# A change to a kernel

A Trainium2 kernel in raw Bass. Each change is traced through the code before it is run; then its result is given, and at the end why.

## The inputs

From the reference program:

~~~python
kernel_name = 'mk_vit_tower_cls_d1_tok_img4096_r4_869221'
~~~

The reference program's inputs, by name, type and shape:

~~~text
x: float32 [32, 128, 64, 2]
cls_tok: float32 [1, 1, 1024]
L0_tok_log_dt: float32 [128]
L0_tok_B: float32 [128, 64, 2]
L0_tok_inv_A_real: float32 [128, 64]
L0_tok_A_imag: float32 [128, 64]
L0_attn_Wq: float32 [1024, 1024]
L0_attn_Wk: float32 [256, 1024]
L0_attn_Wv: float32 [256, 1024]
L0_attn_Wo: float32 [1024, 1024]
L0_ffn_w: float32 [1024, 1024]
L0_ffn_b: float32 [1024]
~~~

## The kernel

This version passes the check below. Parts that the changes do not touch are left out, as marked.

~~~python
from contextlib import ExitStack
from dataclasses import dataclass
import math
from typing import Any
import numpy as np
import concourse.bass as bass
from concourse import mybir
F32 = mybir.dt.float32
F32R = mybir.dt.float32r
BF16 = mybir.dt.bfloat16
I32 = mybir.dt.int32
ALU = mybir.AluOpType
ACT = mybir.ActivationFunctionType
AX = mybir.AxisListType
P = 128
NB = 32
NH = 128
NS = 64
L = 1024
JB = 8
PB = L // JB
HEADS, HKV, DH = 32, 8, 32
GQ = HEADS // HKV
HALVES = HEADS // 16
EC = L // P
# ... lines 26 to 28 left out
BK = 512
MAGIC = 12582912.0
# ... lines 31 to 33 left out
CP, CH = 16, 8
NCP = NH // CP
SLOTS = 2 * JB + 2
C_ID, C_MASK = 0, P
# ... lines 38 to 42 left out
C_IOTA, C_SWAP, C_QT = 0, PB, PB + P
C_MIX = PB + P + 8
C_ALL = C_KEEP + C_MIX
# ... lines 46 to 83 left out
def exists(tile, count):
    return not fixed(tile) or 0 <= number(tile) < count
def has_rows(tile):
    return not fixed(tile) or -1 <= number(tile) < NB
def last_rows(tile):
    return at(tile, -1)
def at_least(eng, sem, value):
    if isinstance(value, int) and value <= 0:
        return
# ... lines 93 to 99 stand in the diff
    ("xin", 8192, (NB, NS, 2), F32), ("kb", 12288, (CP, PB), F32), ("sn", 14336, (CP, PB), F32),
    ("m1", 16384, (2, CH, JB, NB), F32), ("m2", 20480, (2, CH, JB, NB), F32),
    ("eb", 24576, (3, CP, PB), F32), ("rates", 30720, (2, NH), F32),
    ("warm", 30976, (2 * PB,), F32), ("warm_r", 31232, (2 * PB,), F32R),
    ("dup", 44096, (SLOTS, NS, 2), F32), ("wj", 46400, (2, JB - 1, NS), F32), ("mag", 47296, (JB - 1, NS), F32),
    ("gr", 48192, (JB, NS), F32), ("gi", 48704, (JB, NS), F32), ("wk", 49216, (2, JB - 1, NS), F32),
    ("tw", 50112, (JB - 1, NS), F32), ("bin", 50560, (NS, 2), F32), ("aim", 50688, (NS,), F32),
    ("ex_x", 50752, (NS + 1,), F32), ("ex_k", 50824, (NS + 1,), F32), ("ex_r", 50896, (NS + 1,), F32),
# ... lines 108 to 114 stand in the diff
RAW = (("cls_sb", 28736, (L,), F32),
       ("raw2", 31808, (4, L), F32), ("raw1", 35904, (4, L), F32), ("raw0", 40000, (4, L), F32))
W_PREP = (("w_raw", 36928, (4, L), F32), ("wq", 50496, (2, L), BF16))
ATTENTION = (
    ("xT_hi", 24576, (2, EC, P + 2), F32R), ("xT_lo", 26656, (2, EC, P + 2), F32R),
    ("hbuf", 28736, (2, L), F32), ("xn", 30784, (L,), F32), ("sm", 31808, (2, GQ, P), F32),
    ("qT", 32832, (HALVES, GQ, P), F32), ("kT", 33856, (2, HALVES, P), F32), ("v_sb", 34368, (2, KV), F32),
    ("pr", 34880, (4, GQ, P), F32), ("pT", 36928, (HALVES, 4, GQ * P), F32), ("ctxo", 41024, (HALVES, GQ * P), F32),
    ("ra", 42048, (BK,), F32), ("rb", 42560, (BK,), F32), ("rsq", 43072, (BK,), F32), ("rsk", 43584, (KV,), F32),
    ("c_end", 43840, (EC, P), F32), ("q_end", 44864, (L,), F32), ("k_end", 45888, (KV,), F32),
    ("v_end", 46144, (KV,), F32), ("wq8", 46400, (EC, L), BF16))
WO_RAW = (("wo_raw", 0, (EC, L), F32),)
FFN = (
# ... lines 128 to 136 left out
def overlaid(nc, ctx, *layouts):
    tensors = {}
    for i, layout in enumerate(layouts):
        with ExitStack() as placed:
            end = 0
            for name, first, shape, dtype in layout:
                assert first >= end and first % 8 == 0, name
                if first > end:
                    placed.enter_context(nc.sbuf_tensor(f"gap{i}_{end}", [P, first - end], F32))
                tensors[name] = placed.enter_context(nc.sbuf_tensor(name, [P] + list(shape), dtype))
                end = first + -(-columns(shape, dtype) // 8) * 8
                assert end <= ARENA, name
    ctx.enter_context(nc.sbuf_tensor("arena", [P, ARENA], F32))
    return tensors
def overlaid_banks(nc, ctx, *layouts):
# ... lines 152 to 156 left out
    ctx.enter_context(nc.psum_tensor("banks", [P, 8, BK], F32))
# ... lines 158 to 165 left out
def exponential(nc, v, link, o, n):
    x, k, r, p, ib = o["x"], o["k"], o["r"], o["p"], o["ib"]
    link(nc.vector.tensor_scalar(x[:, 0:n], x[:, 0:n], -87.0, 88.0, ALU.max, ALU.min))
    link(nc.vector.tensor_scalar(k[:, 0:n], x[:, 0:n], 1.4426950408889634, MAGIC, ALU.mult, ALU.add))
    link(nc.vector.tensor_scalar(k[:, 0:n], k[:, 0:n], -MAGIC, None, ALU.add))
    link(nc.vector.scalar_tensor_tensor(r[:, 0:n], k[:, 0:n], -0.693359375, x[:, 0:n], ALU.mult, ALU.add))
    link(nc.vector.scalar_tensor_tensor(r[:, 0:n], k[:, 0:n], 2.12194440e-4, r[:, 0:n], ALU.mult, ALU.add))
    link(nc.vector.tensor_scalar(p[:, 0:n], r[:, 0:n], 1.0 / 5040.0, None, ALU.mult))
    for f in (720.0, 120.0, 24.0, 6.0, 2.0, 1.0):
        link(nc.vector.scalar_tensor_tensor(p[:, 0:n], p[:, 0:n], 1.0 / f, r[:, 0:n], ALU.add, ALU.mult))
    link(nc.vector.tensor_scalar(ib[:, 0:n], k[:, 0:n], 127.0, 8388608.0, ALU.add, ALU.mult))
    link(nc.vector.tensor_scalar(p[:, 0:n], p[:, 0:n], 1.0, None, ALU.add))
    link(nc.vector.tensor_tensor(x[:, 0:n], p[:, 0:n], ib[:, 0:n].bitcast(F32), ALU.mult))
def mix_stage(nc, ctx, x, log_dt, B, inv_A, A_im, consts, h_dram, sbuf, psum, cst, ident_b, half_c, rows_stored,
              products, rows_out, load_next):
    OUT_BANKS = 4
    S_DECAY, S_TURN = 2 * JB, 2 * JB + 1
    def sem(name):
        return ctx.enter_context(nc.semaphore("mix_" + name))
    def block_of(slot):
        return 2 * (slot % (JB // 2)) + slot // (JB // 2)
    xin, yb, ho = sbuf["xin"], sbuf["yb"], sbuf["ho"]
    c1, c2, m1, m2 = sbuf["c1"], sbuf["c2"], sbuf["m1"], sbuf["m2"]
    dup, wj, mag, kb, sn = sbuf["dup"], sbuf["wj"], sbuf["mag"], sbuf["kb"], sbuf["sn"]
    gr, gi, wk, tw, eb, rates = sbuf["gr"], sbuf["gi"], sbuf["wk"], sbuf["tw"], sbuf["eb"], sbuf["rates"]
    warm, warm_r, bin_, aim = sbuf["warm"], sbuf["warm_r"], sbuf["bin"], sbuf["aim"]
# ... lines 192 to 198 stand in the diff
    iota = cst_mix[:, C_IOTA:C_IOTA + PB]
    quarter = cst_mix[:, C_QT:C_QT + 1]
    swap = cst_mix[:, C_SWAP:C_SWAP + P]
    x_loaded = [sem(f"x_loaded{i}") for i in range(NB // 4)]
    cst_loaded = sem("cst_loaded")
    b_loaded = sem("b_loaded")
    in_loaded = sem("in_loaded")
    small = sem("small")
    warm_set = sem("warm_set")
    for_act = sem("for_act")
    sines = sem("sines")
    turn_in = sem("turn_in")
    turned = sem("turned")
    turned_out = sem("turned_out")
    phases = sem("phases")
    wholes = sem("wholes")
    fracs = sem("fracs")
    mags = sem("mags")
# ... lines 217 to 229 stand in the diff
        sp.dma_start(o["x"][:, 0:NS], inv_A).then_inc(in_loaded, 16)
        sp.dma_start(o["x"][:, NS:NS + 1], log_dt.rearrange("(h a) -> h a", a=1)).then_inc(in_loaded, 16)
        sp.dma_start(aim[:], A_im).then_inc(in_loaded, 16)
        sp.dma_start(cst[:], consts[:, 0:C_KEEP]).then_inc(cst_loaded, 16)
        sp.dma_start(cst_mix[:], consts[:, C_KEEP:C_ALL]).then_inc(cst_loaded, 16)
        for r in range(XR):
            sp.dma_start(xin[:, 4 * r:4 * r + 4], x[4 * r:4 * r + 4].rearrange("c h n r -> h c n r")
                         ).then_inc(x_loaded[r], 16)
        sp.dma_start(bin_[:], B).then_inc(b_loaded, 16)
        load_next(sp)
        for k in range(NCP):
            for half in range(2):
                sp.wait_ge(rows_out, unit(k, half, PAIRS))
                for j in range(JB // 2):
                    h0 = k * CP + half * CH
                    sp.dma_start(h_dram[0:NB, h0:h0 + CH, 2 * j * PB:2 * (j + 1) * PB],
                                 ho[NB * j:NB * j + NB, half, :, :]).then_inc(rows_stored[half], 16)
    def gpsimd(pool):
        nc.gpsimd.memset(warm[:], 0.0).then_inc(warm_set, 1)
        nc.gpsimd.memset(warm_r[:].bitcast(F32), 0.0).then_inc(warm_set, 1)
        nc.gpsimd.memset(half_c[:], -0.5)
        def phase(k):
            at_least(pool, sin_done, k - 1)
            for h in range(CP):
                t = nc.gpsimd.tensor_scalar(yb[:, k % 2, h, :], iota, rates[:, 1, k * CP + h:k * CP + h + 1],
                                            quarter, ALU.mult, ALU.add)
            t.then_inc(phases, 1)
# ... lines 257 to 262 stand in the diff
            fraction(k)
            if k + 1 < NCP:
                phase(k + 1)
    def tensor(pe, between):
        pe.wait_ge(warm_set, 2)
        for j in range(4):
            nc.tensor.matmul(ps[0][32 * j:32 * j + 32, 0:2 * PB], warm[:, 0:32], warm[:], start=True, stop=True)
        for i in range(2):
            for j in range(4):
# ... lines 272 to 278 stand in the diff
                pe.wait_ge(turn_in, 1)
            if kind == "swap":
                pe.wait_ge(turned_out, XR + 1)
            if r >= OUT_BANKS:
                pe.wait_ge(turned_out, r - OUT_BANKS + 1)
            bank = ps[r % OUT_BANKS]
            if kind == "swap":
                hs = NH // XR
                mm = nc.tensor.matmul(bank[:], swap, c1[:, i * hs:(i + 1) * hs, :].rearrange("p h c -> p (h c)"),
                                      start=True, stop=True)
            elif kind == "x":
                for q in range(4):
                    mm = nc.tensor.transpose(bank[:, q * P:(q + 1) * P],
                                             xin[:, 4 * i + q].rearrange("h n r -> h (n r)"), ident)
            else:
                for q, slot in enumerate((S_DECAY, S_TURN)):
# ... lines 295 to 314 stand in the diff
                        for jj in range(2):
                            h = 2 * i + e
                            slots = slice(jj * (JB // 2), (jj + 1) * (JB // 2))
                            cols = slice((2 * e + jj) * PB, (2 * e + jj + 1) * PB)
                            for term in (m1, m2):
                                mm = nc.tensor.matmul(bank[:, cols],
                                                      term[:, half, h, slots].rearrange("p j c -> p (j c)"),
                                                      eb[:, k % 3, half * CH + h, :],
                                                      start=term is m1, stop=term is m2)
                    mm.then_inc(rows_ready, 1)
                    if (k, half) == (NCP - 1, 1):
# ... lines 326 to 333 stand in the diff
                               bank[:].rearrange("p (c h) -> p c h", c=4)).then_inc(turned_out, 1)
            elif kind == "swap":
                hs = NH // XR
                nc.scalar.copy(c2[:, i * hs:(i + 1) * hs, :].rearrange("p h c -> p (h c)"),
                               bank[:]).then_inc(turned_out, 1)
            else:
                nc.scalar.copy(rates[:], bank[:, 0:2 * P].rearrange("p (q h) -> p q h", q=2)).then_inc(turned_out, 1)
        def magnitudes(k, h0, n):
            if h0 == 0:
                at_least(act, rows_ready, 2 * PAIRS * (k - 2))
            for h in range(h0, h0 + n):
                a = nc.scalar.activation(eb[:, k % 3, h, :], iota, ACT.Exp,
                                         scale=rates[:, 0, k * CP + h:k * CP + h + 1])
            if h0 + n == CP:
                a.then_inc(mags, 1)
        def sine(k):
# ... lines 350 to 369 stand in the diff
                if k >= 1:
                    act.wait_ge(rows_stored[half], 16 * JB // 2 * k)
                for i in range(PAIRS):
                    act.wait_ge(rows_ready, unit(k, half, i + 1))
                    nc.scalar.copy(ho[:, half, 2 * i:2 * i + 2, :],
                                   ps[i][:].rearrange("p (e q) -> p e q", e=2)).then_inc(rows_out, 1)
                    if (k, half) == (NCP - 1, 1):
                        between(i)
                    if i < 2 and k + 2 < NCP:
                        magnitudes(k + 2, 8 * half + 4 * i, 4)
                    if half == 0 and i == 2 and k + 1 < NCP:
                        sine(k + 1)
    def vector(v):
        count = [0]
        def link(ins):
            count[0] += 1
            ins.then_inc(small, 1)
            v.wait_ge(small, count[0])
        V = nc.vector
        def powers(k):
            v.wait_ge(mags, k + 1)
# ... lines 391 to 411 stand in the diff
        link(V.scalar_tensor_tensor(ta[:], tb[:], -6.28125, di[:], ALU.mult, ALU.add))
        link(V.scalar_tensor_tensor(ta[:], tb[:], -(2.0 * math.pi - 6.28125), ta[:], ALU.mult, ALU.add))
        link(V.tensor_scalar(turn[:], ta[:], 1.0 / (2.0 * math.pi), None, ALU.mult))
        V.tensor_scalar(ta[:], ta[:], PI_DOWN, -PI_DOWN, ALU.min, ALU.max).then_inc(for_act, 1)
        for q in range(2):
            V.tensor_copy(dup[:, S_DECAY, :, q], dr[:])
            last = V.tensor_copy(dup[:, S_TURN, :, q], turn[:])
        last.then_inc(turn_in, 1)
        for slot in range(1, JB):
            V.tensor_scalar(wj[:, 0, slot - 1, :], turn[:], float(PB * block_of(slot)), 0.25, ALU.mult, ALU.add)
            last = V.tensor_scalar(wj[:, 1, slot - 1, :], turn[:], float(PB * block_of(slot)), None, ALU.mult)
# ... lines 423 to 449 stand in the diff
        V.tensor_tensor(s2[:], tb[:], a, ALU.mult)
        link(V.tensor_tensor(tc[:], tc[:], aim[:], ALU.mult))
        link(V.tensor_tensor(s2[:], s2[:], tc[:], ALU.add))
        V.scalar_tensor_tensor(s1[:], s1[:], 2.0, den[:], ALU.mult, ALU.mult)
        link(V.scalar_tensor_tensor(s2[:], s2[:], -2.0, den[:], ALU.mult, ALU.mult))
        def times(re, im, t, ar, ai, br, bi, between=lambda: None):
            V.tensor_tensor(re, ar, br, ALU.mult)
            link(V.tensor_tensor(t, ai, bi, ALU.mult))
            link(V.tensor_tensor(re, re, t, ALU.subtract))
            between()
# ... lines 460 to 465 stand in the diff
        for q in range(2):
            last = V.tensor_tensor(wj[:, q], wj[:, q], mag[:], ALU.mult)
        link(last)
        many = [P, JB - 1, NS]
        def real_tables():
            V.tensor_copy(dup[:, 0:JB, :, 0], gr[:])
            V.tensor_scalar(dup[:, 0:JB, :, 1], gr[:], -1.0, None, ALU.mult).then_inc(turn_in, 1)
        times(gr[:, 1:JB], gi[:, 1:JB], tw[:], gr[:, 0:1, :].to_broadcast(many), gi[:, 0:1, :].to_broadcast(many),
              wj[:, 0], wj[:, 1], real_tables)
        for q in range(2):
            last = V.tensor_scalar(dup[:, JB:2 * JB, :, q], gi[:], -1.0, None, ALU.mult)
        last.then_inc(turn_in, 1)
        def coefficients(k, half):
            at_least(v, rows_ready, unit(k - 1, half, PAIRS))
            hs = slice(k * CP + half * CH, k * CP + (half + 1) * CH)
            for part, (own, term) in enumerate(((c1, m1), (c2, m2))):
                t = V.tensor_tensor(
                    term[:, half], own[:, hs, :].unsqueeze(2).to_broadcast([P, CH, JB, NB]),
# ... lines 484 to 495 stand in the diff
            if k + 1 < NCP:
                whole(k + 1)
            coefficients(k, 1)
    return Engines(sync, gpsimd, tensor, scalar, vector)
def attention_stage(nc, ctx, cls, h_dram, ctx_dram, tail_dram, ml_dram, v0_dram, scale_dram, sbuf, psum, small_sb, cst,
                    ident_b, half_c, h_stored, products, rows_out, raw_in, load_wo, load_w, shared):
    XROUNDS = EC * P // BK
    STEPS = HKV
    WHOLE = P + 1
    TAIL = (-1, 1)
    def sem(name):
        return ctx.enter_context(nc.semaphore("att_" + name))
    w_hi = [sbuf[f"w_hi{b}"] for b in range(NBLK)]
    w_lo = [sbuf[f"w_lo{b}"] for b in range(NBLK)]
    raw = [sbuf[f"raw{b}"] for b in range(NBLK)]
    ident = cst[:, C_ID:C_ID + P]
    cls_sb, w_raw, wq, wq8 = sbuf["cls_sb"], sbuf["w_raw"], sbuf["wq"], sbuf["wq8"]
    xT_hi, xT_lo, hbuf, xn, sm = sbuf["xT_hi"], sbuf["xT_lo"], sbuf["hbuf"], sbuf["xn"], sbuf["sm"]
    qT, kT, v_sb, pr, pT, ctxo = sbuf["qT"], sbuf["kT"], sbuf["v_sb"], sbuf["pr"], sbuf["pT"], sbuf["ctxo"]
    ra, rb, rsq, rsk, c_end = sbuf["ra"], sbuf["rb"], sbuf["rsq"], sbuf["rsk"], sbuf["c_end"]
    q_end, k_end, v_end = sbuf["q_end"], sbuf["k_end"], sbuf["v_end"]
    ml, ri, st, mv, ve, rstd, gate, wmax, wsc, winv = small_sb
    ps = [psum[f"att_ps{i}"] for i in range(8)]
    S_BANK = ps[0:4]
    PT_BANK = ps[4]
    Y_BANK = ps[5]
# ... lines 522 to 530 left out
    turned = sem("turned")
    hi_done = sem("hi_done")
    lo_done = sem("lo_done")
    ROUNDS = [("w", i) for i in range(2 * EC)] + [("x", i) for i in range(XROUNDS)] + \
             [("w", i) for i in range(2 * EC, NBLK * EC)]
    R_MIX, R_CLS, R_ALL = EC, 2 * EC, len(ROUNDS)
# ... lines 537 to 616 left out
    def sync(sp, load_first, load_scales):
# ... lines 618 to 632 left out
        def load_w_pair(i):
            if i < 2:
                sp.wait_ge(turned, R_CLS)
# ... lines 636 to 666 left out
        sp.dma_start(cls_sb[:], cls.rearrange("a b e -> (a b) e").to_broadcast([P, L])).then_inc(cls_in, 16)
        for half in range(2):
            sp.wait_ge(h_stored[half], 16 * JB // 2 * NCP)
        sp.dma_start(hbuf[0:NB, 1, :], h_dram[0:NB, P - 1, :]).then_inc(h_end_in, 16)
        sp.dma_start(hbuf[NB:P, 1, :], cls.rearrange("a b e -> (a b) e").to_broadcast([P - NB, L])
                     ).then_inc(h_end_in, 16)
        sp.dma_start(h_dram[NB, NB:P], cls.rearrange("a b e -> (a b) e").to_broadcast([P - NB, L])
# ... lines 674 to 676 left out
    def gpsimd(pool):
# ... lines 678 to 681 left out
        def rope_sum(t, blk):
# ... lines 683 to 693 left out
            G.tensor_tensor(dst, ra[rows, 0:cols], rb[rows, 0:cols], ALU.add).then_inc(rope_ready, 1)
        def normalise_p(b, g):
            n = STEPS * number(b) + g
            pool.wait_ge(inverse_ready, n + 1)
            G.tensor_tensor(pr[:, g % 4], pr[:, g % 4], ri[:, g % 2, :].unsqueeze(2).to_broadcast([P, GQ, P]),
# ... lines 699 to 704 left out
        def quantise_w(u):
            pool.wait_ge(w_rounded, u + 1)
            at_least(pool, w_turned, u - 1)
            G.tensor_scalar(wq[:, u % 2, :], w_raw[:, u % 4, :], -MAGIC, None, ALU.add).then_inc(quantised, 1)
# ... lines 709 to 735 left out
    def pe_round(pe, r):
        kind, i = ROUNDS[r]
        if r == 0:
            pe.wait_ge(products, 2 * NCP)
# ... lines 740 to 744 left out
        if kind == "x" and i == 0:
            pe.wait_ge(cls_xn_ready, 1)
        if kind == "w" and i % EC == 0:
            pe.wait_ge(raw_in[i // EC], 32 if i == 0 else 64)
        bank = ps[r % 4 + (4 if r < R_MIX else 0)]
        for q in range(4):
            src = xn[:, (4 * i + q) * P:(4 * i + q + 1) * P] if kind == "x" else \
                raw[i // EC][:, q, (i % EC) * P:(i % EC + 1) * P]
            mm = nc.tensor.transpose(bank[:, q * P:(q + 1) * P], src, ident)
        mm.then_inc(turned, 1)
    def tensor(pe, turn_wo, project_first):
        PARTS = ((xT_hi, w_hi), (xT_hi, w_lo), (xT_lo, w_hi))
        def project(t, n0, n1):
            for n in range(n0, n1):
                blk, r = divmod(n, EC * 3)
                e, part = divmod(r, 3)
# ... lines 761 to 774 left out
                x_part, w_part = PARTS[part]
                tok = 0 if blk == 0 and not last_rows(t) else 1
                mm = nc.tensor.matmul(bank[:], x_part[:, t[1], e, tok:tok + P], w_part[blk][:, e, :],
                                      start=(r == 0), stop=(r == EC * 3 - 1))
                if r == EC * 3 - 1:
                    mm.then_inc(projected, 1)
        def turn_k(t):
# ... lines 782 to 786 left out
            for a in range(HALVES):
                mm = nc.tensor.transpose(Y_BANK[:, a * P:(a + 1) * P], rsk[:, a * P:(a + 1) * P], ident)
            mm.then_inc(k_turned, 1)
        def turn_q(b, half):
# ... lines 791 to 799 left out
            for q in range(GQ):
                mm = nc.tensor.transpose(Y_BANK[:, q * P:(q + 1) * P], rsq[:, q * P:(q + 1) * P], ident)
            mm.then_inc(q_turned, 1)
        def turn_x(n, r):
# ... lines 804 to 807 left out
            for q in range(4):
                mm = nc.tensor.transpose(Y_BANK[:, q * P:(q + 1) * P],
                                         xn[:, (4 * r + q) * P:(4 * r + q + 1) * P], ident)
            mm.then_inc(x_turned, 1)
        def turn_w(u):
# ... lines 813 to 821 left out
            for i in range(EC):
                mm = nc.tensor.transpose(bank[:, i * P:(i + 1) * P], wq[:, u % 2, i * P:(i + 1) * P], ident_b[:])
            mm.then_inc(w_turned, 1)
        def scores(b, half):
# ... lines 826 to 830 left out
            for q in range(GQ):
                for j in range(4):
                    rows = slice(DH * j, DH * (j + 1))
                    mm = nc.tensor.matmul(S_BANK[j][:, q * P:(q + 1) * P], qT[rows, half, q, :],
                                          kT[rows, b[1], half, :], start=True, stop=True)
            mm.then_inc(scored, 1)
        def turn_p(b, g):
# ... lines 838 to 840 left out
            for q in range(GQ):
                mm = nc.tensor.transpose(PT_BANK[:, q * P:(q + 1) * P], pr[:, g % 4, q, :], ident)
            mm.then_inc(p_turned, 1)
        def weigh(b, half):
# ... lines 845 to 854 left out
            for j in range(4):
                g = 4 * half + j
                for q in range(GQ):
                    mm = nc.tensor.matmul(Y_BANK[DH * q:DH * (q + 1), j * P:(j + 1) * P],
                                          v_sb[:, b[1], g * DH:(g + 1) * DH],
                                          pT[:, half, j, q * P:(q + 1) * P], start=True, stop=True)
            mm.then_inc(weighed, 1)
# ... lines 862 to 905 left out
    def act_round(act, r):
        kind, i = ROUNDS[r]
        if r == 0:
            act.wait_ge(products, 2 * NCP)
        act.wait_ge(turned, r + 1)
        bank = ps[r % 4 + (4 if r < R_MIX else 0)]
        if kind == "x":
            nc.scalar.copy(xT_hi[:, :, 4 * i:4 * i + 4, 0],
                           bank[:].rearrange("p (c k) -> p c k", c=4)[:, :, 0].unsqueeze(1)
                           .to_broadcast([P, 2, 4])).then_inc(hi_done, 1)
# ... lines 916 to 992 left out
    def vector(v, lower_wo, split_first):
        V = nc.vector
        def lower_round(r):
            kind, i = ROUNDS[r]
            v.wait_ge(hi_done, r + 1)
            bank = ps[r % 4 + (4 if r < R_MIX else 0)]
            if kind == "x":
                V.tensor_tensor(xT_lo[:, :, 4 * i:4 * i + 4, 0],
                                bank[:].rearrange("p (c k) -> p c k", c=4)[:, :, 0].unsqueeze(1)
                                .to_broadcast([P, 2, 4]),
                                xT_hi[:, :, 4 * i:4 * i + 4, 0].bitcast(F32), ALU.subtract).then_inc(lo_done, 1)
            else:
                V.tensor_tensor(w_lo[i // EC][:, i % EC, :], bank[:], w_hi[i // EC][:, i % EC, :].bitcast(F32),
                                ALU.subtract).then_inc(lo_done, 1)
        def statistics(n):
# ... lines 1008 to 1018 left out
            V.tensor_scalar(ve[:], mv[:, 1:2], 1e-5, None, ALU.add).then_inc(var_ready, 1)
        def normalise(n):
# ... lines 1021 to 1023 left out
            if last_rows(n):
                v.wait_ge(turned, R_CLS + XROUNDS)
            V.tensor_scalar(xn[:], hbuf[:, n[1], :], mv[:, 0:1], rstd[:], ALU.subtract, ALU.mult
                            ).then_inc(xn_ready, 1)
        def split_x(n, r):
            v.wait_ge(x_hi, 2 * nth(n) + r + 1)
            V.tensor_tensor(xT_lo[:, n[1], 4 * r:4 * r + 4, 1:WHOLE],
                            Y_BANK[:].rearrange("p (c k) -> p c k", c=4),
                            xT_hi[:, n[1], 4 * r:4 * r + 4, 1:WHOLE].bitcast(F32), ALU.subtract
                            ).then_inc(x_lo, 1)
        def rotate(t, blk):
# ... lines 1035 to 1048 left out
            V.tensor_tensor(a, bank, cst[rows, cos:cos + DH].unsqueeze(1).to_broadcast([count, heads, DH]),
                            ALU.mult)
            V.tensor_tensor(b[:, :, 0:hd], bank[:, :, hd:DH],
                            cst[rows, sin:sin + hd].unsqueeze(1).to_broadcast([count, heads, hd]), ALU.mult)
            V.tensor_tensor(b[:, :, hd:DH], bank[:, :, 0:hd],
                            cst[rows, sin + hd:sin + DH].unsqueeze(1).to_broadcast([count, heads, hd]),
# ... lines 1055 to 1064 left out
        def mask(b, g):
# ... lines 1066 to 1068 left out
            V.tensor_tensor(sm[:, g % 2], S_BANK[g % 4][:].rearrange("p (q k) -> p q k", q=GQ),
                            cst[:, C_MASK:C_MASK + P].unsqueeze(1).to_broadcast([P, GQ, P]),
                            ALU.add).then_inc(masked, 1)
# ... lines 1072 to 1078 left out
        def inverse(b, g):
# ... lines 1080 to 1082 left out
            V.reciprocal(ri[:, g % 2, :], ml[:, b[1], 1, heads_of(g)]).then_inc(inverse_ready, 1)
        def round_w(u):
# ... lines 1085 to 1091 left out
            V.reciprocal(winv[:, u:u + 1], wsc[:, u:u + 1]).then_inc(winv_ready, 1)
            v.wait_ge(winv_ready, u + 1)
            V.tensor_scalar(w_raw[:, u % 4, :], w_raw[:, u % 4, :], winv[:, u:u + 1], MAGIC, ALU.mult, ALU.add
# ... lines 1095 to 1132 left out
        def cls_statistics():
# ... lines 1134 to 1139 left out
            V.tensor_scalar(ve[:], mv[:, 1:2], 1e-5, None, ALU.add).then_inc(cls_var_ready, 1)
        for r in range(R_CLS + XROUNDS):
            if r == R_MIX + 4:
                cls_statistics()
            if r == R_MIX + 7:
                v.wait_ge(cls_rstd_ready, 1)
                V.tensor_scalar(xn[:], cls_sb[:], mv[:, 0:1], rstd[:], ALU.subtract, ALU.mult
# ... lines 1147 to 1156 left out
def ffn_stage(nc, ctx, bias, h_dram, ctx_dram, tail_dram, v0_dram, scale_dram, ml_dram, out, sbuf, psum, cst, ident_b, half_c,
# ... lines 1158 to 1161 left out
    def sem(name):
        return ctx.enter_context(nc.semaphore("ffn_" + name))
    wo_raw, wo_hi, wo_lo, wq8 = sbuf["wo_raw"], sbuf["wo_hi"], sbuf["wo_lo"], sbuf["wq8"]
    w_scale, bias_sb, ctx_in = sbuf["w_scale"], sbuf["bias_sb"], sbuf["ctx_in"]
    h_in = [sbuf["h_in0"], sbuf["h_in1"]]
    cT_hi, cT_lo, h1, hb, xn, xr = sbuf["cT_hi"], sbuf["cT_lo"], sbuf["h1"], sbuf["hb"], sbuf["f_xn"], sbuf["xr"]
    ya, yo, xq, xqT = sbuf["ya"], sbuf["yo"], sbuf["xq"], sbuf["xqT"]
    prod, ctx_end, c_end = sbuf["prod"], sbuf["ctx_end"], sbuf["c_end"]
    q_end, k_end, v_end = sbuf["q_end"], sbuf["k_end"], sbuf["v_end"]
    ml_end, s_end, nm_end, e_end, w_end = sbuf["ml_end"], sbuf["s_end"], sbuf["nm_end"], sbuf["e_end"], sbuf["w_end"]
    st, mv, ve, rstd, gate, xm, xs, xi = small_sb
    ident = cst[:, C_ID:C_ID + P]
    C_BANK = [psum["ffn_c0"], psum["ffn_c1"]]
    Y_BANK = [psum["ffn_y0"], psum["ffn_y1"]]
    O_BANK = [psum["ffn_o0"], psum["ffn_o1"]]
# ... lines 1177 to 1251 left out
    def load_scales(sp):
        sp.wait_ge(rope_ready, NBLK * (NB + 1))
        sp.wait_ge(scales_out, 16)
        sp.dma_start(w_scale[:], scale_dram.to_broadcast([P, L])).then_inc(scales_in, 16)
        sp.wait_ge(scored, 2 * NB)
        sp.dma_start(bias_sb[:], bias.rearrange("(a o) -> a o", a=1).to_broadcast([P, L])).then_inc(bias_in, 16)
    def sync(sp):
# ... lines 1259 to 1268 left out
        def body(t):
# ... lines 1270 to 1275 left out
            if at(t, 2):
                sp.wait_ge(v0_out, 16)
                for q in range(GQ):
                    sp.dma_start(tail_dram[NB:P].rearrange("t (g q d) -> t g q d", g=HKV, q=GQ)[:, :, q, :],
                                 v0_dram.rearrange("o (g d) -> o g d", g=HKV).to_broadcast([P - NB, HKV, DH])
# ... lines 1281 to 1291 left out
    def gpsimd(pool):
        def body(t):
            u = number(t)
            if exists(t, NT):
# ... lines 1296 to 1301 left out
                nc.gpsimd.tensor_tensor(hb[:, t[1], :], h1[:, t[1], :], bias_sb[:], ALU.add).then_inc(biased, 1)
            c = shifted(t, -1)
            if exists(c, NT):
# ... lines 1305 to 1307 left out
                nc.gpsimd.tensor_tensor(yo[:, c[1], :], ya[:, c[1], :], hb[:, c[1], :], ALU.add).then_inc(out_ready, 1)
# ... lines 1309 to 1311 left out
    def project(pe, t, n0, n1):
        u = number(t)
        for n in range(n0, n1):
            half, r = divmod(n, PER_HALF)
            e, part = divmod(r, 3)
# ... lines 1317 to 1321 left out
            c_part, w_part = PARTS[part]
            mm = nc.tensor.matmul(O_BANK[half][:], c_part[:, t[1], e, :], w_part[:, e, half * BK:(half + 1) * BK],
                                  start=(r == 0), stop=(r == PER_HALF - 1))
            if r == PER_HALF - 1:
                mm.then_inc(out_proj, 1)
    def turn_wo(pe, r):
        b, f = divmod(r, EC)
# ... lines 1329 to 1333 left out
        for q in range(4):
            mm = nc.tensor.transpose(O_BANK[r % 2][:, q * P:(q + 1) * P],
                                     wo_raw[:, 4 * b + q, f * P:(f + 1) * P], ident)
        mm.then_inc(wo_turned, 1)
# ... lines 1338 to 1343 left out
    def copy_wo(act, r):
        b, f = divmod(r, EC)
        act.wait_ge(wo_turned, r + 1)
        nc.scalar.copy(wo_hi[:, f, b * BK:(b + 1) * BK], O_BANK[r % 2][:]).then_inc(wo_hi_done, 1)
    def lower_wo(v, r):
        b, f = divmod(r, EC)
        v.wait_ge(wo_hi_done, r + 1)
        nc.vector.tensor_tensor(wo_lo[:, f, b * BK:(b + 1) * BK], O_BANK[r % 2][:],
                                wo_hi[:, f, b * BK:(b + 1) * BK].bitcast(F32), ALU.subtract).then_inc(wo_lo_done, 1)
# ... lines 1353 to 1362 left out
    def lower_ctx(v, n, r):
        v.wait_ge(c_hi, 2 * number(n) + r + 1)
        nc.vector.tensor_tensor(cT_lo[:, n[1], 4 * r:4 * r + 4, :].rearrange("p c k -> p (c k)"), turned_ctx(n, r),
                                cT_hi[:, n[1], 4 * r:4 * r + 4, :].rearrange("p c k -> p (c k)").bitcast(F32),
                                ALU.subtract).then_inc(c_lo, 1)
# ... lines 1368 to 1372 left out
    def tensor(pe):
        def turn_last_rows(n, r):
            pe.wait_ge(ctx_loaded[n[1]], 16 * (n[0] + 1))
            for q in range(4):
                mm = nc.tensor.transpose(C_BANK[r][:, q * P:(q + 1) * P],
                                         ctx_in[:, n[1], (4 * r + q) * P:(4 * r + q + 1) * P], ident)
            mm.then_inc(c_turned, 1)
        def turn_c_end():
            pe.wait_ge(ctx_saved, 2 * NB)
            for c in range(EC):
                mm = nc.tensor.transpose(C_BANK[c // 4][:, (c % 4) * P:(c % 4 + 1) * P], c_end[:, c, :], ident)
            mm.then_inc(c_end_turned, 1)
        def turn_xq(c):
# ... lines 1386 to 1388 left out
            for q in range(EC):
                mm = nc.tensor.transpose(psb[:, q * P:(q + 1) * P], xq[:, c[1], q * P:(q + 1) * P], ident_b[:])
            mm.then_inc(xq_turned, 1)
        def dense_layer(c, half):
# ... lines 1393 to 1396 left out
            for e in range(EC):
                mm = nc.tensor.matmul(Y_BANK[half][:], xqT[:, c[1], e, :], wq8[:, e, half * BK:(half + 1) * BK],
                                      start=(e == 0), stop=(e == EC - 1))
            mm.then_inc(dense, 1)
# ... lines 1401 to 1435 left out
    def vector(v):
        V = nc.vector
        def residual(t, half):
# ... lines 1439 to 1444 left out
            V.tensor_tensor(h1[:, t[1], cols], O_BANK[half][:], h_in[t[1]][:, cols], ALU.add).then_inc(resid, 1)
            v.wait_ge(resid, 2 * u + half + 1)
            V.bn_stats(st[:, half, :], h1[:, t[1], cols]).then_inc(stats, 1)
        def variance(t):
# ... lines 1449 to 1453 left out
            V.tensor_scalar(ve[:], mv[:, 1:2], 1e-5, None, ALU.add).then_inc(var_ready, 1)
        def quantise(t):
            u = number(t)
            v.wait_ge(rstd_ready, u + 1)
            V.tensor_scalar(xn[:], h1[:, t[1], :], mv[:, 0:1], rstd[:], ALU.subtract, ALU.mult).then_inc(normed, 1)
# ... lines 1459 to 1463 left out
            V.reciprocal(xi[:], xs[:, t[1], :]).then_inc(inverse_ready, 1)
            v.wait_ge(inverse_ready, u + 1)
            V.tensor_scalar(xr[:], xn[:], xi[:], MAGIC, ALU.mult, ALU.add).then_inc(rounded, 1)
# ... lines 1467 to 1470 left out
            V.tensor_scalar(xq[:, t[1], :], xr[:], -MAGIC, None, ALU.add).then_inc(xq_ready, 1)
# ... lines 1472 to 1482 left out
        def link(ins):
            linked[0] += 1
            ins.then_inc(end_link, 1)
            v.wait_ge(end_link, linked[0])
        def end_scores():
            v.wait_ge(p_turned, 8 * NB)
            link(V.tensor_tensor(prod[R].rearrange("p (a q r) -> p a q r", a=HALVES, q=GQ),
                                 q_end[R].rearrange("p (a q r) -> p a q r", a=HALVES, q=GQ),
                                 k_end[R].rearrange("p (a r) -> p a r", a=HALVES).unsqueeze(2)
                                 .to_broadcast([NB, HALVES, GQ, P]), ALU.mult))
            link(V.tensor_reduce(s_end[R], prod[R].rearrange("p (h d) -> p h d", d=DH), AX.X, ALU.add))
            v.wait_ge(ml_in, 16)
            link(V.scalar_tensor_tensor(nm_end[R], s_end[R], -1.0, ml_end[R, 0], ALU.mult, ALU.min))
            V.tensor_tensor(w_end[R, 0], nm_end[R], ml_end[R, 0], ALU.subtract)
            V.tensor_tensor(w_end[R, 1], nm_end[R], s_end[R], ALU.add).then_inc(end_args, 1)
        def end_weights():
            v.wait_ge(end_exp, 1)
            link(V.tensor_tensor(e_end[R, 0], e_end[R, 0], ml_end[R, 1], ALU.mult))
            link(V.tensor_tensor(s_end[R], e_end[R, 0], e_end[R, 1], ALU.add))
            link(V.reciprocal(s_end[R], s_end[R]))
            link(V.tensor_tensor(w_end[R], e_end[R], s_end[R].unsqueeze(1).to_broadcast([NB, 2, HEADS]), ALU.mult))
            for a in range(HALVES):
                heads = slice(16 * a, 16 * a + 16)
                t = V.tensor_tensor(
                    prod[R, a * BK:(a + 1) * BK].rearrange("p (j q d) -> p j q d", q=GQ, j=4),
                    v_end[R, a * P:(a + 1) * P].rearrange("p (j d) -> p j d", j=4).unsqueeze(2)
                    .to_broadcast([NB, 4, GQ, DH]),
                    w_end[R, 1, heads].rearrange("p (q j) -> p j q", q=GQ).unsqueeze(3)
                    .to_broadcast([NB, 4, GQ, DH]), ALU.mult)
            link(t)
        def end_context():
            v.wait_ge(c_end_turned, 1)
            for a in range(HALVES):
                heads = slice(16 * a, 16 * a + 16)
                t = V.tensor_tensor(
                    ctx_end[R, a * BK:(a + 1) * BK].rearrange("p (j q d) -> p j q d", q=GQ, j=4),
                    C_BANK[a][R].rearrange("p (j q d) -> p j q d", q=GQ, j=4),
                    w_end[R, 0, heads].rearrange("p (q j) -> p j q", q=GQ).unsqueeze(3)
                    .to_broadcast([NB, 4, GQ, DH]), ALU.mult)
            link(t)
            V.tensor_tensor(ctx_end[R], ctx_end[R], prod[R], ALU.add).then_inc(end_ready, 1)
# ... lines 1524 to 1551 left out
def program(nc, x, cls_tok, log_dt, B, inv_A, A_im, Wq, Wk, Wv, Wo, w, bias, consts, out):
    h_dram = nc.dram_tensor("h_rows", (NB + 1, P, L), F32, kind="Internal").ap()
    ctx_dram = nc.dram_tensor("ctx_turned", (NB, P, L), F32, kind="Internal").ap()
    tail_dram = nc.dram_tensor("ctx_last_rows", (P, L), F32, kind="Internal").ap()
    ml_dram = nc.dram_tensor("softmax_last_rows", (NB, 2 * HEADS), F32, kind="Internal").ap()
    v0_dram = nc.dram_tensor("cls_value", (1, KV), F32, kind="Internal").ap()
    scale_dram = nc.dram_tensor("w_scales", (1, L), F32, kind="Internal").ap()
    with ExitStack() as ctx:
        sbuf = overlaid(nc, ctx, MIX, MIX_LOOP, WEIGHTS, RAW, W_PREP, ATTENTION, WO_RAW, FFN)
        psum = overlaid_banks(
            nc, ctx,
            [(f"mix_ps{i}", (BK,), F32) for i in range(4)] + [("mix_g", (2, JB, NH), F32)],
# ... lines 1564 to 1566 left out
        def sb(name, shape, dt=F32):
            return ctx.enter_context(nc.sbuf_tensor(name, [P] + list(shape), dt))
        def sem(name):
            return ctx.enter_context(nc.semaphore(name))
        cst = sb("cst", (C_KEEP,))
        ident_b = sb("ident_b", (P,), BF16)
# ... lines 1573 to 1580 left out
        products = sem("mix_products")
# ... lines 1582 to 1586 left out
        def load_qkv(sp):
            raw0 = sbuf["raw0"]
            sp.dma_start(raw0[:, 0:2, :], Wk.rearrange("(t p) e -> p t e", p=P)).then_inc(raw_in[0], 16)
            sp.dma_start(raw0[:, 2:4, :], Wv.rearrange("(t p) e -> p t e", p=P)).then_inc(raw_in[0], 16)
            for b in range(1, NBLK):
                for j in range(4):
                    sp.dma_start(sbuf[f"raw{b}"][DH * j:DH * (j + 1)],
                                 Wq[(b - 1) * BK + j * P:(b - 1) * BK + (j + 1) * P, :]
                                 .rearrange("(q d) e -> d q e", d=DH)).then_inc(raw_in[b], 16)
        def load_wo(sp):
            for b in range(2):
                sp.dma_start(sbuf["wo_raw"][:, 4 * b:4 * b + 4, :],
# ... lines 1599 to 1609 left out
        with nc.Block() as block:
            @block.sync
            def _(sp):
# ... lines 1613 to 1616 left out
            def _(pool):
# ... lines 1618 to 1621 left out
            def _(pe):
# ... lines 1623 to 1626 left out
            def _(act):
# ... lines 1628 to 1631 left out
            def _(v):
# ... lines 1633 to 1651 left out
~~~

## The check

Each version is built for the chip and then run in the instruction-level simulator with its race detector on. The run must end, and the outputs must be finite and agree with the reference within bounds. A version can fail by a data race, a semaphore race, a deadlock, NaN or inf, wrong values, a read of memory that it has not written, or a refusal by the build. The simulator fills memory that was never written with NaN and refuses most reads of bytes that still belong to an earlier tile. The race detector takes semaphore waits and drains, with what follows from them, as order. Queue order serves between TensorE's matmuls and transposes, except in the row-tile case below; on another engine it does not order a compute instruction's write after an earlier compute instruction's read, whatever the distance. It also counts as data races, when nothing orders them, two engines on one PSUM bank and 32-partition quadrant, reads included; two matmuls from different row tiles of one tiling mode into one bank and quadrant; and two Pool instructions in which different Q7 cores both read or both write the same 16 partitions, the cores being counted from each operand's start partition. A wait on an engine's compute instruction covers its earlier compute instructions. Most reads of SBUF or PSUM bytes last written under another tensor's name are refused, padding included.

## Change 1, to the kernel above

~~~diff
--- before.py
+++ after.py
@@ -93,7 +93,7 @@
     eng.wait_ge(sem, value)
 def columns(shape, dtype):
     return int(np.prod(shape)) * mybir.dt.size(dtype) // 4
-ARENA = 52016
+ARENA = 52080
 W_BLOCK = 2 * EC * BK
 MIX = (
     ("c1", 0, (NH, NB), F32), ("c2", 4096, (NH, NB), F32),
@@ -108,7 +108,8 @@
     ("ex_p", 50968, (NS + 1,), F32), ("ex_ib", 51040, (NS + 1,), I32),
     ("dr", 51112, (NS,), F32), ("di", 51176, (NS,), F32), ("em", 51240, (NS,), F32), ("turn", 51304, (NS,), F32),
     ("s1", 51368, (NS,), F32), ("s2", 51432, (NS,), F32), ("ta", 51496, (NS,), F32), ("tb", 51560, (NS,), F32),
-    ("tc", 51624, (NS,), F32), ("den", 51688, (NS,), F32), ("cst_mix", 51752, (C_MIX,), F32))
+    ("tc", 51624, (NS,), F32), ("den", 51688, (NS,), F32), ("cst_mix", 51752, (C_MIX,), F32),
+    ("te", 52016, (NS,), F32))
 MIX_LOOP = (("yb", 8192, (2, CP, PB), F32), ("ho", 44096, (2, CH, 2 * PB), F32))
 WEIGHTS = tuple((f"w_{part}{b}", W_BLOCK * b + EC * BK * i, (EC, BK), F32R)
                 for b in range(NBLK) for i, part in enumerate(("hi", "lo")))
@@ -192,7 +193,7 @@
     o = {k: sbuf["ex_" + k] for k in ("x", "k", "r", "p", "ib")}
     dr, di, em, turn = sbuf["dr"], sbuf["di"], sbuf["em"], sbuf["turn"]
     s1, s2, ta, tb, tc, den = sbuf["s1"], sbuf["s2"], sbuf["ta"], sbuf["tb"], sbuf["tc"], sbuf["den"]
-    cst_mix = sbuf["cst_mix"]
+    cst_mix, te = sbuf["cst_mix"], sbuf["te"]
     ps = [psum[f"mix_ps{i}"] for i in range(OUT_BANKS)]
     g_ps = psum["mix_g"]
     ident = cst[:, C_ID:C_ID + P]
@@ -217,13 +218,18 @@
     sin_done = sem("sin_done")
     powers_ready = sem("powers_ready")
     rows_ready = sem("rows_ready")
+    decays = sem("decays")
+    em_link = sem("em_link")
+    first_products = sem("first_products")
+    em_ready = sem("em_ready")
     XR = NB // 4
     PAIRS = CH // 2
     R_SMALL = 3
+    G_TURNS = 2 * JB // 4
     TURNS = [("x", i) for i in range(R_SMALL)] + [("small", 0)] + [("x", i) for i in range(R_SMALL, XR)] + \
-            [("swap", i) for i in range(XR)]
-    G_TURNS = 2 * JB // 4
-    ROUNDS = len(TURNS) + G_TURNS
+            [("swap", i) for i in range(OUT_BANKS)] + [("g", i) for i in range(G_TURNS)] + \
+            [("swap", i) for i in range(OUT_BANKS, XR)]
+    COPIED = [turn for turn in TURNS if turn[0] != "g"]
     def unit(k, half, i):
         return PAIRS * (2 * k + half) + i
     def sync(sp):
@@ -257,6 +263,25 @@
         def fraction(k):
             pool.wait_ge(wholes, k + 1)
             nc.gpsimd.tensor_tensor(yb[:, k % 2], yb[:, k % 2], kb[:], ALU.subtract).then_inc(fracs, 1)
+        links = [0]
+        def link(ins):
+            links[0] += 1
+            ins.then_inc(em_link, 1)
+            pool.wait_ge(em_link, links[0])
+        pool.wait_ge(decays, 1)
+        link(nc.gpsimd.tensor_scalar(te[:], dr[:], -24.0, 1.0 / 64.0, ALU.max, ALU.mult))
+        link(nc.gpsimd.tensor_scalar(em[:], te[:], 1.0 / 5040.0, None, ALU.mult))
+        for f in (720.0, 120.0, 24.0, 6.0, 2.0, 1.0):
+            link(nc.gpsimd.tensor_scalar(em[:], em[:], 1.0 / f, None, ALU.add))
+            link(nc.gpsimd.tensor_tensor(em[:], em[:], te[:], ALU.mult))
+        for _ in range(6):
+            link(nc.gpsimd.tensor_scalar(te[:], em[:], 2.0, None, ALU.add))
+            link(nc.gpsimd.tensor_tensor(em[:], em[:], te[:], ALU.mult))
+        nc.gpsimd.tensor_copy(te[:], em[:]).then_inc(em_ready, 1)
+        pool.wait_ge(turned_out, R_SMALL + 2)
+        for h in range(CP // 2, CP):
+            t = nc.gpsimd.tensor_scalar(yb[:, 0, h, :], iota, rates[:, 1, h:h + 1], quarter, ALU.mult, ALU.add)
+        t.then_inc(phases, 1)
         pool.wait_ge(powers_ready, 1)
         phase(1)
         for k in range(1, NCP):
@@ -272,7 +297,17 @@
                 nc.tensor.matmul(ps[j][:, i * PB:(i + 1) * PB], warm_r[32 * j:32 * j + 32, 0:P],
                                  warm_r[32 * j:32 * j + 32, 0:PB], start=True, stop=True)
         pe.wait_ge(cst_loaded, 32)
-        for r, (kind, i) in enumerate(TURNS):
+        for kind, i in TURNS:
+            if kind == "g":
+                if i % (G_TURNS // 2) == 0:
+                    pe.wait_ge(turn_in, 2 + 2 * i // G_TURNS)
+                for q in range(4):
+                    part, slot = divmod(4 * i + q, JB)
+                    mm = nc.tensor.transpose(g_ps[:, part, slot, :],
+                                             dup[:, 4 * i + q].rearrange("h n r -> h (n r)"), ident)
+                mm.then_inc(turned, 1)
+                continue
+            r = COPIED.index((kind, i))
             if kind == "x":
                 pe.wait_ge(x_loaded[i], 16)
             if kind == "small":
@@ -295,20 +330,15 @@
                     mm = nc.tensor.transpose(bank[:, q * P:(q + 1) * P],
                                              dup[:, slot].rearrange("h n r -> h (n r)"), ident)
             mm.then_inc(turned, 1)
-        for i in range(G_TURNS):
-            if i % (G_TURNS // 2) == 0:
-                pe.wait_ge(turn_in, 2 + 2 * i // G_TURNS)
-            for q in range(4):
-                part, slot = divmod(4 * i + q, JB)
-                mm = nc.tensor.transpose(g_ps[:, part, slot, :],
-                                         dup[:, 4 * i + q].rearrange("h n r -> h (n r)"), ident)
-            mm.then_inc(turned, 1)
-        pe.wait_ge(turned_out, len(TURNS))
+        pe.wait_ge(turned_out, len(COPIED))
         for k in range(NCP):
             pe.wait_ge(powers_ready, k + 1)
             for half in range(2):
-                pe.wait_ge(products, 2 * k + half + 1)
+                if (k, half) != (0, 0):
+                    pe.wait_ge(products, 2 * k + half + 1)
                 for i in range(PAIRS):
+                    if (k, half) == (0, 0):
+                        pe.wait_ge(first_products, i + 1)
                     at_least(pe, rows_out, unit(k, half, i) - OUT_BANKS + 1)
                     bank = ps[i]
                     for e in range(2):
@@ -326,8 +356,8 @@
                         between(i)
     def scalar(act, between):
         def copy_round(r):
-            kind, i = TURNS[r]
-            act.wait_ge(turned, r + 1)
+            kind, i = COPIED[r]
+            act.wait_ge(turned, TURNS.index((kind, i)) + 1)
             bank = ps[r % OUT_BANKS]
             if kind == "x":
                 nc.scalar.copy(c1[:, :, 4 * i:4 * i + 4].rearrange("p h c -> p c h"),
@@ -350,20 +380,26 @@
             act.wait_ge(fracs, k + 1)
             at_least(act, powers_ready, k)
             nc.scalar.activation(sn[:], yb[:, k % 2], ACT.Sin, scale=TWO_PI_DOWN).then_inc(sin_done, 1)
-        for r in range(XR + 1):
-            copy_round(r)
         act.wait_ge(for_act, 1)
         nc.scalar.activation(s1[:], ta[:], ACT.Sin).then_inc(sines, 1)
         nc.scalar.activation(s2[:], ta[:], ACT.Sin, scale=0.5).then_inc(sines, 1)
+        for r in range(R_SMALL + 1):
+            copy_round(r)
         act.wait_ge(for_act, 2)
         nc.scalar.activation(wj[:], wk[:], ACT.Sin, scale=TWO_PI_DOWN).then_inc(sines, 1)
         for slot in range(1, JB):
             nc.scalar.activation(mag[:, slot - 1, :], dr[:], ACT.Exp,
                                  scale=float(PB * block_of(slot))).then_inc(sines, 1)
-        for i in range(XR):
+        act.wait_ge(turned_out, R_SMALL + 1)
+        for r in range(R_SMALL + 1, XR + 1):
+            copy_round(r)
+            magnitudes(0, 2 * (r - R_SMALL - 1), 2)
+        for i in range(OUT_BANKS):
             copy_round(XR + 1 + i)
-            magnitudes(0, 2 * i, 2)
+        magnitudes(0, CP - 6, 6)
         sine(0)
+        for i in range(OUT_BANKS, XR):
+            copy_round(XR + 1 + i)
         magnitudes(1, 0, CP)
         for k in range(NCP):
             for half in range(2):
@@ -391,21 +427,13 @@
             v.wait_ge(sin_done, k + 1)
             V.tensor_tensor(eb[:, k % 3], eb[:, k % 3], sn[:], ALU.mult).then_inc(powers_ready, 1)
         def whole(k):
-            v.wait_ge(phases, k + 1)
+            v.wait_ge(phases, k + 2)
             at_least(v, fracs, k)
             V.tensor_scalar(kb[:], yb[:, k % 2], MAGIC, -MAGIC, ALU.add, ALU.add).then_inc(wholes, 1)
-        def turns_of(k):
-            for h in range(CP):
-                t = V.tensor_scalar(yb[:, k, h, :], iota, rates[:, 1, k * CP + h:k * CP + h + 1],
-                                    quarter, ALU.mult, ALU.add)
-            t.then_inc(phases, 1)
-            whole(k)
-            v.wait_ge(wholes, k + 1)
-            V.tensor_tensor(yb[:, k], yb[:, k], kb[:], ALU.subtract).then_inc(fracs, 1)
         v.wait_ge(in_loaded, 48)
         exponential(nc, v, link, o, NS + 1)
         a, dt = o["x"][:, 0:NS], o["x"][:, NS:NS + 1]
-        V.tensor_scalar(dr[:], a, dt, -1.0, ALU.mult, ALU.mult)
+        V.tensor_scalar(dr[:], a, dt, -1.0, ALU.mult, ALU.mult).then_inc(decays, 1)
         link(V.tensor_scalar(di[:], aim[:], dt, None, ALU.mult))
         link(V.tensor_scalar(tb[:], di[:], 1.0 / (2.0 * math.pi), MAGIC, ALU.mult, ALU.add))
         link(V.tensor_scalar(tb[:], tb[:], -MAGIC, None, ALU.add))
@@ -423,27 +451,23 @@
         link(last)
         link(V.tensor_scalar(wk[:], wj[:], MAGIC, -MAGIC, ALU.add, ALU.add))
         V.tensor_tensor(wk[:], wj[:], wk[:], ALU.subtract).then_inc(for_act, 1)
+        v.wait_ge(turned_out, R_SMALL + 1)
         v.wait_ge(cst_loaded, 32)
-        V.tensor_copy(ident_b[:], ident)
-        link(V.tensor_scalar(tb[:], dr[:], -24.0, 1.0 / 64.0, ALU.max, ALU.mult))
-        link(V.tensor_scalar(em[:], tb[:], 1.0 / 5040.0, None, ALU.mult))
-        for f in (720.0, 120.0, 24.0, 6.0, 2.0, 1.0):
-            link(V.scalar_tensor_tensor(em[:], em[:], 1.0 / f, tb[:], ALU.add, ALU.mult))
-        for _ in range(6):
-            link(V.scalar_tensor_tensor(em[:], em[:], 2.0, em[:], ALU.add, ALU.mult))
-        v.wait_ge(turned_out, XR + 1)
-        turns_of(0)
+        for h in range(CP // 2):
+            t = V.tensor_scalar(yb[:, 0, h, :], iota, rates[:, 1, h:h + 1], quarter, ALU.mult, ALU.add)
+        t.then_inc(phases, 1)
+        link(V.tensor_tensor(den[:], a, a, ALU.mult))
+        link(V.tensor_tensor(tc[:], aim[:], aim[:], ALU.mult))
+        link(V.tensor_tensor(den[:], den[:], tc[:], ALU.add))
+        link(V.reciprocal(den[:], den[:]))
         v.wait_ge(sines, 2)
         link(V.tensor_tensor(tb[:], s2[:], s2[:], ALU.mult))
         link(V.tensor_scalar(tb[:], tb[:], 2.0, None, ALU.mult))
         link(V.tensor_scalar(tc[:], tb[:], -1.0, 1.0, ALU.mult, ALU.add))
+        v.wait_ge(em_ready, 1)
         link(V.tensor_tensor(tc[:], tc[:], em[:], ALU.mult))
         link(V.tensor_tensor(tc[:], tc[:], tb[:], ALU.subtract))
         link(V.scalar_tensor_tensor(tb[:], em[:], 1.0, s1[:], ALU.add, ALU.mult))
-        link(V.tensor_tensor(den[:], a, a, ALU.mult))
-        link(V.tensor_tensor(s1[:], aim[:], aim[:], ALU.mult))
-        link(V.tensor_tensor(den[:], den[:], s1[:], ALU.add))
-        link(V.reciprocal(den[:], den[:]))
         V.tensor_tensor(s2[:], tc[:], a, ALU.mult)
         link(V.tensor_tensor(s1[:], tb[:], aim[:], ALU.mult))
         link(V.tensor_tensor(s1[:], s1[:], s2[:], ALU.subtract))
@@ -460,6 +484,10 @@
             V.tensor_tensor(im, ar, bi, ALU.mult)
             link(V.tensor_tensor(t, ai, br, ALU.mult))
             link(V.tensor_tensor(im, im, t, ALU.add))
+        v.wait_ge(phases, 2)
+        V.tensor_scalar(kb[:], yb[:, 0], MAGIC, -MAGIC, ALU.add, ALU.add).then_inc(wholes, 1)
+        v.wait_ge(wholes, 1)
+        V.tensor_tensor(yb[:, 0], yb[:, 0], kb[:], ALU.subtract).then_inc(fracs, 1)
         v.wait_ge(b_loaded, 16)
         times(gr[:, 0, :], gi[:, 0, :], tb[:], s1[:], s2[:], bin_[:, :, 0], bin_[:, :, 1])
         v.wait_ge(sines, 3 + JB - 1)
@@ -484,12 +512,23 @@
                     g_ps[:, part, :, hs].rearrange("p j h -> p h j").unsqueeze(3)
                     .to_broadcast([P, CH, JB, NB]), ALU.mult)
             t.then_inc(products, 1)
+        def first_coefficients(i):
+            for part, (own, term) in enumerate(((c1, m1), (c2, m2))):
+                t = V.tensor_tensor(
+                    term[:, 0, 2 * i:2 * i + 2], own[:, 2 * i:2 * i + 2, :].unsqueeze(2).to_broadcast([P, 2, JB, NB]),
+                    g_ps[:, part, :, 2 * i:2 * i + 2].rearrange("p j h -> p h j").unsqueeze(3)
+                    .to_broadcast([P, 2, JB, NB]), ALU.mult)
+            t.then_inc(first_products, 1)
         powers(0)
-        v.wait_ge(turned, ROUNDS)
-        v.wait_ge(turned_out, len(TURNS))
-        coefficients(0, 0)
+        v.wait_ge(turned, TURNS.index(("g", G_TURNS - 1)) + 1)
+        v.wait_ge(turned_out, XR + 2)
+        for i in range(PAIRS):
+            first_coefficients(i)
+        v.wait_ge(first_products, PAIRS)
+        V.tensor_copy(ident_b[:], ident).then_inc(products, 1)
+        coefficients(0, 1)
         whole(1)
-        coefficients(0, 1)
+        v.wait_ge(turned_out, len(COPIED))
         for k in range(1, NCP):
             coefficients(k, 0)
             powers(k)
~~~

### Trace

1. Hunks in order.
- ARENA goes from 52016 to 52080. A new `te` (64 fp32) sits at 52016 in `MIX`.
- `te` is bound to a local name. Four semaphores appear: `decays`, `em_link`, `first_products`, `em_ready`.
- `TURNS` now holds swap 0..3, then g 0..3, then swap 4..7. `COPIED` is `TURNS` without the g entries.
- Pool computes `em` and writes yb[0] heads 8..15.
- PE runs the g turns inside the loop. The first half of the products is waited per pair.
- ACT does the sines first, then copies, with other `magnitudes` splits, and `sine(0)` between the swap groups.
- Vector loses `turns_of`, marks `dr` with `decays`, writes yb[0] heads 0..7, reorders `den`, runs the fraction earlier, adds `first_coefficients`, and moves `ident_b` and `whole(1)`.

2. Placement. C_MIX = 128+128+8 = 264, and 51752+264 = 52016, a multiple of 8. `te` ends at 52080 = ARENA. Every other layout already fitted in 52016, so no later tensor shares the bytes of `te`. SBUF grows by 256 bytes per partition. The total cannot be formed, since C_KEEP and the small tensors are left out. Arena bytes are 208320 against roughly 212992 usable.

3. Turn indices. TURNS: x0..x2 at 0..2, small at 3, x3..x7 at 4..8, swap0..3 at 9..12, g0..3 at 13..16, swap4..7 at 17..20. COPIED: x and small at 0..8, swap0..7 at 9..16, 17 entries. ACT waits `TURNS.index(...) + 1`: x0 waits 1, swap0 waits 10, swap4 waits 18. On PE, swap4 has r = 13 and bank 1, last used by r = 9. Its wait `r - OUT_BANKS + 1` = 10 covers the copy of index 9. `g_ps` is 8 KiB, four banks of its own beside `mix_ps0..3`.

4. Does the early write of `yb` hit `xin`, whose columns 8192..12288 it overlays? yb[0,h] lies on xin[n=h], 128 columns each. Vector writes h 0..7, over x rounds 0 and 1. It waits `turned_out, R_SMALL + 1` = 4, so x0, x1, x2 and small have been copied, hence transposed and loaded. Pool writes h 8..15, over rounds 2 and 3, after `turned_out` 5, which includes x3. yb[1] lies on x4..x7. `phase(1)` follows `powers_ready` 1, which follows `sin_done` 1, issued by ACT after x7's copy. The DMAs still landing in xin[16:32] touch other bytes. The order holds at each of the three writers.

5. `rates` for those writes: written at ACT round 3, and 4 and 5 both lie past it. `iota` and `quarter` on Pool arrive through PE's `cst_loaded` 32, then `turned`, then `turned_out`.

6. Pool's `em`. `decays` is incremented by the instruction that writes `dr`. Steps: te = max(dr,-24)/64; em = te/5040; six times em = (em + 1/f)·te; six times te = em+2, em = em·te. That is the old (em+2)·em. Each step is linked by `em_link`, counted only on Pool, so the Q7 hazard the Trainium skill describes for consecutive Pool instructions is met by a wait, and all operands start at partition 0 anyway. The closing `tensor_copy(te, em)` carries `em_ready`. Vector waits for it before its first read of `em` and never writes `em` after. All operands are SBUF.

7. For yb[0], `phases` now has two incrementers. Vector's half gives 1 and Pool's half gives 1. Can `phases, 2` be met without one of them? Pool's next increment, `phase(1)`, needs `powers_ready` 1, which Vector issues after that wait. So 2 always means both halves. `whole(k)` waits k+2: for k=1 that is 3, `phase(1)`; for k=7 it is 9, `phase(7)`. `wholes` is 1 from Vector's inline step and 2 from `whole(1)`; Pool's `fraction(1)` wants 2. `kb` is overwritten by `whole(1)` after `at_least(v, fracs, 1)`, so its first reader is done.

8. ACT. s1 and s2 from `ta` after `for_act` 1, then rounds 0..3, then `for_act` 2. Vector gives `for_act` 2 before its own `turned_out` 4 wait, so no circle. `sines`: 2+1+7 = 10 = 3+JB-1. After a self-wait at 4, rounds 4..8 carry magnitudes h 0,2,4,6,8, two each, so 0..9. `magnitudes(0, 10, 6)` does 10..15 and increments `mags`, as 10+6 = CP. `eb` occupies 24576..30720 and overlays nothing of this phase.

9. Deadlock over `sine(0)`. It needs `fracs` 1: Vector needs `em_ready` (Pool, from `decays`), `sines` 2, and `phases` 2 (Pool, `turned_out` 5). ACT reaches 13 copies before `sine(0)`, and PE reaches swap3 with no wait on g. g0 waits `turn_in` 2, from `real_tables`; g2 waits 2+4//4 = 3, from the imaginary tables. Both come from Vector after `b_loaded` and `sines` 10, already passed by ACT. Swap4..7 follow g, and ACT copies them after `sine(0)`. Vector's next waits, `mags` 1, `sin_done` 1, `turned` 17 and `turned_out` 10, need none of swap4..7. The chain ends.

10. `first_coefficients` reads c1 and c2 heads 0..7 and `coefficients(0, 1)` heads 8..15. Swap 0 writes c2 heads 0..15 (hs = 16), at COPIED index 9; `XR + 2` = 10 covers it. Heads 16 and up wait `len(COPIED)` = 17, before k=1. `turned` 17 covers g3, so `g_ps` reads are ordered, and PE does not write those banks again. Meanwhile PE and ACT use only banks of `mix_ps`.

11. Shapes: m1[:,0,2i:2i+2] is [P,2,8,32], and the broadcasts match. PE's pair i reads h = 2i and 2i+1 after `first_products` i+1; the increment sits on the c2 product and covers the c1 one. `products` 1 now comes from the `ident_b` copy, 2 from `coefficients(0, 1)`; the total stays 2·NCP. `ident_b` is read by PE only after `products, 2 * NCP`, which covers it.

12. Vector's reorder. `den` is built with `tc` instead of `s1`, all linked, while ACT may be writing `s1`, which Vector touches only after `sines` 2. `tc` is rewritten after its last reader was linked. `tb` no longer carries the `em` argument. `ho` overlays `dup`, `wj` and `mag`; ACT writes it after `rows_ready`, which follows the g turns and so the final reads of `wj` and `mag`.

13. Weighing. No count disagrees and every moved read has a writer ordered before it. The riskiest new access is the split write of yb[0] over `xin`, closed by `v.wait_ge(turned_out, R_SMALL + 1)` and `pool.wait_ge(turned_out, R_SMALL + 2)`. What remains open is the unseen space total and the two-engine `phases` count. The forecast is a pass.

Verdict before the run: it passes the check (chance of passing: 86 in 100).

### Result

The version passed the check.

## Why change 1 passed

A near version failed with a data race:

~~~text
RaceCondition: Single-core race (core 0)
WRITE(yb) without proper synchronization with prior op READ(xin) which is PE instruction #27, but this WRITE is only synchronized with PE instructions through #26.
Prior Instruction I-1215 :  PE Matmult wait:S[mix_turned_out]>=1 out=[dt.float32@mix_ps0_set:[[512, 128], [1, 128]]] in=[dt.float32@cst_set:[[512, 128], [1, 128]], dt.float32@xin_set+1536:[[4096, 128], [1, 128]]] start_tensor_calc=True stop_tensor_calc=True is_transpose=True tile_size=(128, 128) tile_position=(0, 0) 
[cut]
~~~

From that version to this one:

~~~diff
--- before.py
+++ after.py
@@ -279,5 +279,5 @@
             link(nc.gpsimd.tensor_tensor(em[:], em[:], te[:], ALU.mult))
         nc.gpsimd.tensor_copy(te[:], em[:]).then_inc(em_ready, 1)
-        pool.wait_ge(turned_out, R_SMALL + 1)
+        pool.wait_ge(turned_out, R_SMALL + 2)
         for h in range(CP // 2, CP):
             t = nc.gpsimd.tensor_scalar(yb[:, 0, h, :], iota, rates[:, 1, h:h + 1], quarter, ALU.mult, ALU.add)
~~~

The deciding rule comes from the check: a Pool write over bytes that PE reads must follow, through semaphore waits, the last of those reads. By the layout tables, `yb` and `xin` both start at column 8192, and `yb[0, h]` covers the 128 columns of `xin[n=h]`. Pool writes heads 8 to 15, so the bytes of x rounds 2 and 3.

x3 is entry 4 of `COPIED`, because "small" stands before it. Its copy therefore raises `turned_out` to 5. ACT makes that copy only after `turned` covers the x3 transposes, so `pool.wait_ge(turned_out, R_SMALL + 2)` orders all of them before the Pool write.

The near version waited for `R_SMALL + 1`, that is 4, which ends at the small round. PE issues 4 + 8 warm-up matmuls, 12 transposes for x0 to x2 and 2 for small: 26. The message says the write is synchronized only through #26. Instruction #27 reads `xin_set+1536`, which is 12 × 128, the first row block of x3. Its own wait, `S[mix_turned_out]>=1`, fits r = 4 in bank 0.

Vector's value of 4 suffices, since heads 0 to 7 lie over x0 and x1. The parent kernel waited `XR + 1` before `turns_of(0)`. A pass settles nothing about the chip.

The trace in hindsight. The forecast was right. Step 4 decided it: it placed Pool's heads 8 to 15 over rounds 2 and 3 and named `turned_out` 5 as the count that includes x3, exactly the margin the near version lacked. Step 1 is wrong that Vector "runs the fraction earlier": in Vector's program order it now stands later, after the work that follows `sines` 2, though it needs only `turned_out` 5 where it needed `XR + 1`. Step 10's "PE does not write those banks again" holds only within the mix stage, since the attention stage uses all eight banks after `products, 2 * NCP`. Neither slip bears on the verdict. Step 11's claim that `ident_b` is read only after `products, 2 * NCP` rests partly on left-out lines around its PE readers, and step 2 could not form the full space total. The result settles both for this check: the build found room and no race on `ident_b` was reported. Step 13 still listed the `phases` count as open, which step 7 had closed.

To carry over. When a write into overlaid bytes is split between engines and moved earlier, map each part onto the old tensor's rounds and count the semaphore value that the last overlapping reader's round gives, interposed rounds included.
